# A change to a kernel

A Trainium2 kernel in raw Bass. Each change is traced through the code before it is run; then its result is given, and at the end why.

## The inputs

The reference program's inputs, by name, type and shape:

~~~text
x: float32 [64, 64, 288]
cond_1152: float32 [64, 288]
L0_cond_w_qkv: float32 [288, 864]
L0_cond_b_qkv: float32 [864]
L0_cond_w_proj: float32 [288, 288]
L0_cond_b_proj: float32 [288]
L0_cond_w_fc1: float32 [288, 1152]
L0_cond_b_fc1: float32 [1152]
L0_cond_w_fc2: float32 [1152, 288]
L0_cond_b_fc2: float32 [288]
L0_cond_w_ada: float32 [288, 1728]
L0_cond_b_ada: float32 [1728]
L1_cond_w_adaln: float32 [288, 1728]
L1_cond_b_adaln: float32 [1728]
L1_cond_w_qkv: float32 [288, 864]
L1_cond_b_qkv: float32 [864]
L1_cond_w_proj: float32 [288, 288]
L1_cond_b_proj: float32 [288]
L1_cond_w_gate: float32 [288, 4]
L1_cond_w1: float32 [4, 288, 1152]
L1_cond_b1: float32 [4, 1152]
L1_cond_w2: float32 [4, 1152, 288]
L1_cond_b2: float32 [4, 288]
~~~

## The kernel

This version passes the check below. Parts that the changes do not touch are left out, as marked.

~~~python
import concourse.bass as bass
from concourse import mybir
from contextlib import ExitStack
F32 = mybir.dt.float32
F32R = mybir.dt.float32r
I32 = mybir.dt.int32
ALU = mybir.AluOpType
ACT = mybir.ActivationFunctionType
AX = mybir.AxisListType
P = 128
NSEQ, SEQ, D = 64, 64, 288
HEADS = 16
HD = D // HEADS
HID = 4 * D
EXPERTS = 4
TOKENS = NSEQ * SEQ
TILES = TOKENS // P
BLK = 2 * P
NB = TOKENS // BLK
MCH = HID // P
EPS = 1e-6
# ... lines 22 to 29 stand in the diff
HROWS = P // HG
K_, Q_ = 1, 0
QK_ITEMS = [(q, g) for g in range(HEADS // HG) for q in (K_, Q_)]
NQK = len(QK_ITEMS)
BANK_HEADS = 512 // SEQ
PAIRS = [(0, 0, P), (1, 1, P), (0, 2, P), (1, 3, P), (2, 0, P), (3, 1, P), (4, 4, 3 * TAIL)]
VW = HD + 1
BIAS = 3 * TAIL
W_TAIL = 3 * TAIL + 2
ST_LN1, ST_QK, ST_SCORE, ST_PV, ST_LN2, ST_GATE, ST_ROUTE = range(7)
DEPTH = (ST_LN2, ST_ROUTE)
UP_COLS, DN_COLS = 5 * HID, 2 * MCH * D + D
# ... lines 42 to 44 left out
def piece_at(p):
    return MCH - 1 + 7 * p
def build(nc, x, cond, w_qkv, b_qkv, w_proj, b_proj, w_up, b_up, w_down, b_down, w_ada, b_ada,
          w_gate, out):
    ctx = ExitStack()
    with ctx:
        def sb(name, shape, dt=F32):
            return ctx.enter_context(nc.sbuf_tensor(name, shape, dt))
        def sem(name):
            return ctx.enter_context(nc.semaphore(name))
        X = sb("X", [P, TILES, D])
        hs = [sb(f"hs{i}", [P, 5, MB], F32R) for i in range(2)]
        htok = sb("htok", [P, 8, PAYLOAD])
# ... lines 58 to 60 left out
        gate_bc = sb("gate_bc", [P, 4, D])
        moda_bc = sb("moda_bc", [P, 2, 2 * D])
        modf_bc = sb("modf_bc", [P, 2, 2 * D])
# ... lines 64 to 80 left out
        region = sb("region", [P, EXPERTS])
        ids = sb("ids", [P, TILES, 2])
        beats = sb("beats", [P, 4, EXPERTS, EXPERTS])
# ... lines 84 to 87 left out
        acc = [sb(f"acc{i}", [P, EXPERTS]) for i in range(2)]
        accd = sb("accd", [P, EXPERTS])
        place = sb("place", [P, 4, EXPERTS])
# ... lines 91 to 110 stand in the diff
        barred = sb("barred", [P, NBLK, EXPERTS])
        idx = [sb(f"idx{i}", [P, 4, 2], I32) for i in range(2)]
        own4 = sb("own4", [P, 4, EXPERTS])
        rest4 = sb("rest4", [P, 4, EXPERTS])
        pair = sb("pair", [P, 4, 2])
        pmax = sb("pmax", [P, 4])
        euler = sb("euler", [P, 4, 2])
        psum4 = sb("psum4", [P, 4])
        cw = [sb(f"cw{i}", [P, 4]) for i in range(2)]
        base = (nc.sbuf_base + 31) // 32 * 32
        top = nc.sbuf_usable_end
        class Region:
            def __init__(self, at):
                self.at = at
            def take(self, name, shape, dt=F32):
# ... lines 126 to 130 left out
                assert self.at <= top, (name, self.at, top)
                return t
        ctx.enter_context(nc.sbuf_tensor("fence", [P, (top - base) // 4 - 32], F32))
# ... lines 134 to 136 left out
        up = [Region(up_at[i]).take(f"up{i}", [P, 5, HID], F32R) for i in range(2)]
# ... lines 138 to 170 left out
        gel = [r.take(f"gel{i}", [P, MB]) for i in range(3)]
        gelu_hi = [r.take(f"gelu_hi{i}", [P, MB], F32R) for i in range(3)]
        gelu_lo = [r.take(f"gelu_lo{i}", [P, MB], F32R) for i in range(3)]
# ... lines 174 to 187 left out
        gate_f = [nc.dram_tensor(f"gate_f{l}", (NSEQ, D), F32).ap() for l in range(LAYERS)]
# ... lines 189 to 191 left out
        rows1 = nc.dram_tensor("rows1", (SLOT_BLOCKS * MB, PAYLOAD), F32).ap()
        total = nc.dram_tensor("total", (TOKENS + MB, D), F32).ap()
# ... lines 194 to 197 left out
        scores = ctx.enter_context(nc.psum_tensor("scores", [P, 1024], F32))
        probT_ps = ctx.enter_context(nc.psum_tensor("probT_ps", [P, 1024], F32))
        gemm = [ctx.enter_context(nc.psum_tensor(f"gemm{i}", [P, 512], F32)) for i in range(2)]
        tbank = [ctx.enter_context(nc.psum_tensor(f"tbank{i}", [P, 512], F32)) for i in range(2)]
        logits_ps = [probT_ps[:, 512 * t + 3 * P:512 * t + 3 * P + EXPERTS] for t in range(2)]
        prefix_ps, count_ps = scores[:, 512:512 + 4 * EXPERTS], scores[:, 544:544 + EXPERTS]
        up_ps = [scores[:, 0:MB], scores[:, MB:2 * MB]]
# ... lines 205 to 211 left out
        w1_in, wdn_in, out_done = map(sem, ("w1_in", "wdn_in", "out_done"))
# ... lines 213 to 217 left out
        const_done, route_const, silu_done, silu_mm, silu_sb = map(sem, (
# ... lines 219 to 234 left out
        lg_mm, lg_sb, route, chosen, px_mm, px_sb, pos_done, table_step, table_done = map(sem, (
            "lg_mm", "lg_sb", "route", "chosen", "px_mm", "px_sb", "pos_done", "table_step", "table_done"))
        def seven(pe, dst, stationary, moving, w_first, tail=3 * TAIL):
            for n, (ws, xs, rows) in enumerate(PAIRS[:-1] + [(4, 4, tail)]):
                a, b = (ws, xs) if w_first else (xs, ws)
                mm = pe.matmul(dst, stationary(a, rows), moving(b, rows),
                               start=(n == 0), stop=(n == len(PAIRS) - 1))
            return mm
# ... lines 243 to 275 left out
        def split_w1_lo(dve, ph, c):
# ... lines 277 to 283 left out
            low = w[2 * TAIL:3 * TAIL, 4, cs]
# ... lines 285 to 343 left out
        def store_ada1(sp):
# ... lines 345 to 349 left out
            sp.dma_start(gate_f[1], ada[1][:, 5 * D:6 * D]).then_inc(gates_out[1], 16)
# ... lines 351 to 374 left out
        def route_constants(pool):
            def triangle(out_ap, pattern, start, across):
                pool.affine_select(out=out_ap, in_=out_ap, compare_op=ALU.is_ge, fill=0.0,
                                   base=start, pattern=pattern, channel_multiplier=across).then_inc(route_const, 1)
            def ramp(n, out_ap, pattern, start, across=0):
                pool.wait_ge(route_const, n)
                pool.iota(out_ap, pattern, base=start, channel_multiplier=across,
                          allow_small_or_imprecise_dtypes=True).then_inc(route_const, 1)
# ... lines 383 to 403 stand in the diff
            pool.wait_ge(route_const, n + 9)
        def init_blank(pool):
            pool.wait_ge(ada_mm, 6)
            pool.memset(blank[:, :, :], 0.0).then_inc(blank_done, 1)
            pool.wait_ge(blank_done, 1)
            pool.iota(blank[:, :, EXPERTS], [[P, 4]], base=TOKENS, channel_multiplier=1,
                      allow_small_or_imprecise_dtypes=True).then_inc(blank_done, 1)
            pool.wait_ge(blank_done, 2)
        def start_scalar(act):
# ... lines 413 to 415 left out
            for i in range(2):
                for t in range(2):
                    act.activation(hs[i][BIAS:W_TAIL, 4, t * P:(t + 1) * P], ones[BIAS:W_TAIL, :], ACT.Copy).then_inc(h_one, 1)
# ... lines 419 to 429 left out
        def start_vector(dve):
            dve.memset(scT[TAIL:TAIL + 1, 2, :], 1.0).then_inc(silu_sb, 1)
# ... lines 432 to 434 left out
            dve.tensor_copy(scT[0:TAIL, 2, :], scores[0:TAIL, 2 * NSEQ:3 * NSEQ]).then_inc(silu_sb, 1)
            for n in range(3):
                dve.wait_ge(ada_mm, n + 1)
                src = tbank[n % 2][0:NSEQ, 0:D]
                if n == 1:
                    dve.tensor_scalar(ada_part(n), src, 1.0, None, ALU.add).then_inc(ada_sb, 1)
# ... lines 441 to 444 left out
        def ge(eng, s, value):
            if value > 0:
                eng.wait_ge(s, value)
# ... lines 448 to 467 left out
        def attention(l):
# ... lines 469 to 489 left out
            with nc.Block() as block:
# ... lines 491 to 620 left out
                def _(act):
# ... lines 622 to 634 left out
                    def high(dst, bank, t, done):
                        ts = slice(t * P, (t + 1) * P)
# ... lines 637 to 716 left out
                def _(dve):
                    def low(dst, bank, t, done):
                        ts = slice(t * P, (t + 1) * P)
# ... lines 720 to 787 left out
                    def link(op):
                        op.then_inc(route, 1)
                        linked[0] += 1
                        dve.wait_ge(route, linked[0])
                    def rank(q):
                        i, full = q % 2, [P, 4, EXPERTS, EXPERTS]
                        dve.wait_ge(lg_sb, 4 * q + 4)
                        lg = htok[:, 4 * (q % 2):4 * (q % 2) + 4, 0:EXPERTS]
# ... lines 796 to 803 left out
                        link(dve.tensor_tensor(choice[i][:, :, :, :], rankv[:, :, :].unsqueeze(1).to_broadcast(pairs),
                                               rank_of[:, :, :].unsqueeze(2).to_broadcast(pairs), ALU.is_equal))
                        link(dve.tensor_tensor(sel[i][:, :, :], choice[i][:, 0, :, :], choice[i][:, 1, :, :], ALU.add))
                        link(dve.tensor_reduce(out=accd[:, :], in_=sel[i][:, :, :].rearrange("p t e -> p e t"), axis=AX.X, op=ALU.add))
                        if q:
                            dve.tensor_tensor(acc[i][:, :], acc[1 - i][:, :], accd[:, :], ALU.add).then_inc(chosen, 1)
                        else:
                            dve.tensor_copy(acc[i][:, :], accd[:, :]).then_inc(chosen, 1)
                    def rows_of(q):
                        i, pairs = q % 2, [P, 2, 4, EXPERTS]
                        dve.wait_ge(px_mm, q + 1)
                        dve.tensor_tensor(place[:, :, :], prefix_ps.rearrange("p (t e) -> p t e", e=EXPERTS),
                                          region[:, :].unsqueeze(1).to_broadcast([P, 4, EXPERTS]), ALU.add).then_inc(px_sb, 1)
                        dve.wait_ge(px_sb, q + 1)
                        link(dve.tensor_tensor(where[:, :, :, :], choice[i][:, :, :, :],
                                               place[:, :, :].unsqueeze(1).to_broadcast(pairs), ALU.mult))
                        link(dve.tensor_reduce(out=posf[:, :, :], in_=where[:, :, :, :], axis=AX.X, op=ALU.add))
                        dve.tensor_copy(pos[:, :, 4 * q:4 * q + 4], posf[:, :, :]).then_inc(pos_done, 1)
                    def block_table():
                        done = [0]
                        def link2(op):
# ... lines 825 to 849 stand in the diff
                        if b is not None:
                            if l == 0 and b == 0 and t == 0:
# ... lines 852 to 854 left out
                            res = tbank[t][:, 0:HEADS * VW].rearrange("p (h d) -> p h d", d=VW)
                            dve.reciprocal(rden[t][:, :], res[:, :, HD]).then_inc(o_rec, 1)
                            dve.wait_ge(o_rec, 2 * L + 2 * b + t + 1)
                            ge(dve, ot_mm, 2 * L + 2 * (b - 1) + t + 1)
                            dve.tensor_tensor(o[t][:, :].rearrange("p (h d) -> p h d", d=HD), res[:, :, 0:HD],
                                              rden[t][:, :].unsqueeze(2).to_broadcast([P, HEADS, HD]), ALU.mult).then_inc(o_norm, 1)
# ... lines 861 to 904 left out
                    bias = w5[BIAS:W_TAIL, 4, :]
# ... lines 906 to 921 left out
                def _(pe):
# ... lines 923 to 1010 left out
                    def values(s, t):
                        b = at(s, ST_QK)
                        if b is not None:
                            ts = slice(t * P, (t + 1) * P)
# ... lines 1015 to 1068 left out
                    def projection(s):
                        b = at(s, ST_PV)
                        if b is not None:
                            for t in range(2):
                                ts = slice(t * P, (t + 1) * P)
# ... lines 1074 to 1103 left out
        f1_mm = [sem(f"f1_mm{l}") for l in range(LAYERS)]
        f2_mm = [sem(f"f2_mm{l}") for l in range(LAYERS)]
        gelu_sb = [sem(f"gelu_sb{l}") for l in range(LAYERS)]
        g_hi = [sem(f"g_hi{l}") for l in range(LAYERS)]
        g_lo = [sem(f"g_lo{l}") for l in range(LAYERS)]
        z_bias = [sem(f"z_bias{l}") for l in range(LAYERS)]
        z_gate = [sem(f"z_gate{l}") for l in range(LAYERS)]
        rt_mm = [sem(f"rt_mm{l}") for l in range(LAYERS)]
        m_hi = [sem(f"m_hi{l}") for l in range(LAYERS)]
        m_lo = [sem(f"m_lo{l}") for l in range(LAYERS)]
        rows_in = [[sem(f"rows_in{l}{i}") for i in range(2)] for l in range(LAYERS)]
# ... lines 1115 to 1120 left out
        idx_done, cw_in, pw_in, pw_done, cw_step, cw_done, g_in, add_done = map(sem, (
            "idx_done", "cw_in", "pw_in", "pw_done", "cw_step", "cw_done", "g_in", "add_done"))
        def load_slot_up(sp, i, e):
            one = bass.ds(e, 1)
            sp.dma_start(up[i][:, 0:4, :].bitcast(F32).rearrange("p s n -> p (s n)"),
                         up_d[one, :, :].rearrange("o p n -> p (o n)")).then_inc(upw_in[i], 16)
            sp.dma_start(up[i][0:3 * TAIL, 4, :].bitcast(F32),
                         upt_d[one, :, :].rearrange("o p n -> p (o n)")).then_inc(upw_in[i], 16)
            sp.dma_start(bup[i][:, :], bup_d[one, :, :].rearrange("o p n -> p (o n)")).then_inc(upw_in[i], 16)
# ... lines 1130 to 1135 stand in the diff
            if is_up(p):
                return 64 * (p // 2 + 1) + ((96 if h else 16) if p == PIECES - 1 else 0)
            return (32 if h else 16) * (p // 2 + 1)
        def half_out(p, h):
            return (32 if is_up(p) else 48 if h else 32) * (p // 2 + 1)
        def split_steps(p, c):
            return 12 * ((p + 1) // 2) + 5 * (p // 2) + ((2 if is_up(p) else 1) * min(c, 6 if is_up(p) else 5))
# ... lines 1143 to 1148 stand in the diff
                p, c = divmod(n - piece_at(0), 7)
                return (p, c) if p < PIECES and c < 6 and (is_up(p) or DN_SLICES[c]) else None
            with nc.Block() as block:
                @block.sync
                def _(sp):
# ... lines 1154 to 1161 stand in the diff
                    def gates(b):
                        for half in range(2):
                            sp.dma_start(gate_bc[half * SEQ:(half + 1) * SEQ, :, :],
                                         by_half(gate_f[0], 4 * b, 4, half)).then_inc(zgate_in, 16)
                    def load_half(p, h):
# ... lines 1167 to 1169 left out
                        if is_up(p):
# ... lines 1171 to 1174 left out
                            for w, a, z, to in parts:
                                n = z - a
                                sp.dma_start(upraw[1][:, 2:4, to:to + n],
                                             w[0:2 * P, a:z].rearrange("(s p) n -> p s n", p=P)).then_inc(p_in[0][h], 16)
                                for c in range(3):
                                    sp.dma_start(wrawC[c * TAIL:(c + 1) * TAIL, to:to + n], w[2 * P:D, a:z]).then_inc(p_in[0][h], 16)
                                if e == EXPERTS:
                                    row = (b_proj[1] if to >= 3 * D else b_qkv[1])[a:z]
                                    sp.dma_start(wrawC[BIAS:W_TAIL, to:to + n],
                                                 row.unsqueeze(0).to_broadcast([2, n])).then_inc(p_in[0][h], 16)
                        else:
# ... lines 1186 to 1189 left out
                            if h:
                                sp.dma_start(dnraw[1][:, DB:DB + D], b_down[1 + e].unsqueeze(0).to_broadcast([P, D])).then_inc(p_in[1][h], 16)
                    def store_half(p, h):
                        e = p // 2
                        sp.wait_ge(p_lo, split_steps(p, 3 * h + 3))
                        if is_up(p):
                            cs = slice(h * HID // 2, (h + 1) * HID // 2)
                            sp.dma_start(up_d[e].rearrange("p (s n) -> p s n", n=HID)[:, :, cs],
                                         up[1][:, 0:4, cs].bitcast(F32)).then_inc(p_out[0][h], 16)
# ... lines 1199 to 1205 left out
                    if l == 0:
# ... lines 1207 to 1214 left out
                        for n in range(N):
                            b, m = divmod(n, MCH)
                            if m == 4 and b:
                                sp.wait_ge(z_gate[l], 4 * b)
                                gates(b)
                            if m == 0 and 1 <= b < nblk - 1:
                                sp.wait_ge(m_lo[l], 3 * b)
                                load_rows(b + 1, (b + 1) * MB)
# ... lines 1223 to 1231 left out
                    else:
                        sp.wait_ge(total_out, 16 * NB)
                        for i in range(4):
                            sp.wait_ge(put[i], 64 * NB // 4)
# ... lines 1236 to 1243 stand in the diff
                                sp.wait_ge(cw_in, b - 1)
                            load_rows(b, r0)
                            if b >= 2:
                                sp.wait_ge(f1_mm[l], MCH * (b - 1))
# ... lines 1248 to 1261 stand in the diff
                        for b in range(nblk):
                            for t in range(4):
                                pool.wait_ge(z_gate[l], 4 * b + t + 1)
                                pool.tensor_tensor(X[:, 4 * b + t, :], X[:, 4 * b + t, :], y[:, t, :], ALU.add).then_inc(x_mlp, 1)
# ... lines 1266 to 1308 stand in the diff
                            cs = slice(c * HID // 6, (c + 1) * HID // 6)
                            act.activation(up[1][:, 0:2, cs], upraw[1][:, 2:4, cs], ACT.Copy).then_inc(p_hi, 1)
                            rows = W_TAIL if p == PIECES - 1 else 3 * TAIL
                            act.activation(up[1][0:rows, 4, cs], wrawC[0:rows, cs], ACT.Copy).then_inc(p_hi, 1)
                        else:
                            act.activation(dn_hi(1, *DN_SLICES[c]), dn_raw(1, *DN_SLICES[c]), ACT.Copy).then_inc(p_hi, 1)
# ... lines 1315 to 1319 left out
                    for n in range(N):
                        b, m = divmod(n, MCH)
                        act.wait_ge(f1_mm[l], n + 1)
                        ge(act, g_lo[l], n - 2)
# ... lines 1324 to 1330 stand in the diff
                            rows_hi(b + 1, m - 4)
                        if piece_of(n):
                            split_hi(*piece_of(n))
# ... lines 1334 to 1346 stand in the diff
                            cs = slice(c * HID // 6, (c + 1) * HID // 6)
                            dve.tensor_tensor(up[1][:, 2:4, cs], upraw[1][:, 2:4, cs], up[1][:, 0:2, cs].bitcast(F32),
                                              ALU.subtract).then_inc(p_lo, 1)
                            low = up[1][2 * TAIL:3 * TAIL, 4, cs]
                            dve.tensor_tensor(low, wrawC[2 * TAIL:3 * TAIL, cs], low.bitcast(F32), ALU.subtract).then_inc(p_lo, 1)
                        else:
                            ms = DN_SLICES[c]
# ... lines 1354 to 1377 stand in the diff
                    def link(op):
                        op.then_inc(cw_step, 1)
# ... lines 1380 to 1406 stand in the diff
                        dve.wait_ge(table_done, 3)
                        row_logits(0)
# ... lines 1409 to 1418 stand in the diff
                            dve.tensor_tensor(dn_lo(0, m, m + 1), dn_raw(0, m, m + 1), dn_hi(0, m, m + 1).bitcast(F32),
                                              ALU.subtract).then_inc(wd_lo, 1)
# ... lines 1421 to 1440 stand in the diff
                        i, bank = b % 2, tbank[k % 2]
                        if k == 0:
                            pe.wait_ge(rows_in[l][i], 16 * (b // 2 + 1))
                            ge(pe, m_lo[l], 3 * b)
                        if k == 1:
# ... lines 1446 to 1452 stand in the diff
                        mm.then_inc(rt_mm[l], 1)
                    def rows_up(n):
                        b, m = divmod(n, MCH)
                        i = b % 2 if l else 0
                        if m == 0:
                            pe.wait_ge(m_lo[l], 3 * b + 3)
# ... lines 1459 to 1466 stand in the diff
                        if m == 0 and l:
                            pe.wait_ge(dnw_in[i], 16 * (b // 2 + 1))
# ... lines 1469 to 1478 stand in the diff
                            mm.then_inc(f2_mm[l], 1)
                    if l == 0:
# ... lines 1481 to 1483 left out
                    for n in range(N):
                        b, m = divmod(n, MCH)
                        rows_up(n)
                        if 4 <= m < 7 and b + 1 < nblk:
# ... lines 1488 to 1496 left out
def kernel(x, cond_1152, L0_cond_w_qkv, L0_cond_b_qkv, L0_cond_w_proj, L0_cond_b_proj, L0_cond_w_fc1,
# ... lines 1498 to 1505 left out
    def given(name, a, shape=None):
# ... lines 1507 to 1510 left out
        return nc.dram_tensor(name, a.shape, mybir.dt.from_np(a.dtype), kind="ExternalInput").ap()
# ... lines 1512 to 1536 left out
~~~

## The check

Each version is built for the chip and then run in the instruction-level simulator with its race detector on. The run must end, and the outputs must be finite and agree with the reference within bounds. A version can fail by a data race, a semaphore race, a deadlock, NaN or inf, wrong values, a read of memory that it has not written, or a refusal by the build. The simulator fills memory that was never written with NaN and refuses most reads of bytes that still belong to an earlier tile.

## Change 1, to the kernel above

~~~diff
--- before.py
+++ after.py
@@ -22,8 +22,17 @@
 LAYERS = 2
 TAIL = D - 2 * P
 MB = 4 * P
-MLP_BLOCKS = (TOKENS // MB, 2 * TOKENS // MB + EXPERTS - 1)
-SLOT_BLOCKS = EXPERTS * TOKENS // MB + 1
+LARGE, SMALLB = 13, 9
+STRIDE = TOKENS + MB
+SLOT_BLOCKS = EXPERTS * STRIDE // MB + 1
+UNIT = 2 * P
+NBLK = LARGE + SMALLB
+ENTRY = [x for k in range(8) for x in (LARGE + k, k)] + list(range(8, LARGE)) + [LARGE + 8]
+assert sorted(ENTRY) == list(range(NBLK))
+TILES_OF = ([4] * (TOKENS // MB), [4 if e < LARGE else 2 for e in ENTRY])
+MLP_BLOCKS = tuple(len(t) for t in TILES_OF)
+TILES_TO = tuple([sum(t[:b]) for b in range(len(t) + 1)] for t in TILES_OF)
+LATE = 3
 H0 = EXPERTS + 2
 PAYLOAD = H0 + D
 HG = 4
@@ -91,20 +100,23 @@
         where = sb("where", [P, 2, 4, EXPERTS])
         posf = sb("posf", [P, 2, 4])
         pos = sb("pos", [P, 2, TILES], I32)
-        NBLK = MLP_BLOCKS[1]
-        steps_of = sb("steps_of", [P, 7])
-        jminus = sb("jminus", [P, NBLK, 3])
+        steps_of = sb("steps_of", [P, 2, 8])
         jidx = sb("jidx", [P, NBLK])
-        ecount = sb("ecount", [P, 3])
-        etri = sb("etri", [P, 3, EXPERTS])
-        more = sb("more", [P, EXPERTS, 7])
-        nmore = sb("nmore", [P, EXPERTS])
-        pre = sb("pre", [P, 3, EXPERTS])
-        first = sb("first", [P, 3])
-        firstj = sb("firstj", [P, 3])
+        etri = sb("etri", [P, EXPERTS, EXPERTS])
+        more = sb("more", [P, EXPERTS, 8])
+        nfull = sb("nfull", [P, EXPERTS])
+        pre = sb("pre", [P, EXPERTS, EXPERTS])
+        ends = sb("ends", [P, EXPERTS + 1])
+        nlarge = sb("nlarge", [P, EXPERTS])
+        left = sb("left", [P, EXPERTS])
+        nsmall = sb("nsmall", [P, EXPERTS])
+        sends = sb("sends", [P, EXPERTS])
+        bounds = sb("bounds", [P, NBLK, 3])
+        behind = sb("behind", [P, LARGE, EXPERTS])
+        nbehind = sb("nbehind", [P, LARGE])
+        unused = sb("unused", [P, SMALLB])
         reached = sb("reached", [P, NBLK, 5])
         eidx = sb("eidx", [P, NBLK])
-        base_of = beats[:, :, :, :].rearrange("p t i j -> p (t i j)")[:, 0:3 * NBLK].rearrange("p (j e) -> p j e", e=3)
         kidx = sb("kidx", [P, NBLK])
         table = sb("table", [P, 2, NBLK], I32)
         onehot = sb("onehot", [P, NBLK, EXPERTS])
@@ -383,21 +395,23 @@
             pool.memset(earlier[:, :], 1.0).then_inc(route_const, 1)
             pool.memset(below[:, :, :], 1.0).then_inc(route_const, 1)
             pool.memset(etri[:, :, :], 1.0).then_inc(route_const, 1)
+            pool.memset(ends[:, 0:1], 0.0).then_inc(route_const, 1)
+            pool.memset(ends[:, EXPERTS:EXPERTS + 1], float(LARGE)).then_inc(route_const, 1)
             pool.memset(reached[:, :, 0:1], 1.0).then_inc(route_const, 1)
             pool.memset(reached[:, :, 4:5], 0.0).then_inc(route_const, 1)
             pool.memset(euler[:, :, :], 2.718281828459045).then_inc(route_const, 1)
-            n = 6
+            n = 8
             pool.wait_ge(route_const, n)
             triangle(earlier[:, :], [[1, P]], -1, -1)
             triangle(below[:, :, :], [[1, EXPERTS], [-1, EXPERTS]], -1, 0)
-            triangle(etri[:, :, :], [[1, 3], [-1, EXPERTS]], 0, 0)
+            triangle(etri[:, :, :], [[1, EXPERTS], [-1, EXPERTS]], 0, 0)
             n += 3
             ramp(n, rank_of[:, :, :], [[1, 2], [1, EXPERTS]], 1 - EXPERTS)
-            ramp(n + 1, region[:, :], [[TOKENS, EXPERTS]], 0)
-            ramp(n + 2, steps_of[:, :], [[MB, 7]], MB)
-            ramp(n + 3, jminus[:, :, :], [[1, NBLK], [-1, 3]], -1)
-            ramp(n + 4, jidx[:, :], [[1, NBLK]], 0)
-            ramp(n + 5, ecount[:, :], [[1, 3]], 1)
+            ramp(n + 1, region[:, :], [[STRIDE, EXPERTS]], 0)
+            ramp(n + 2, steps_of[:, 0, :], [[MB, 8]], MB)
+            ramp(n + 3, steps_of[:, 1, :], [[UNIT, 8]], 0)
+            ramp(n + 4, jidx[:, 0:LARGE], [[1, LARGE]], 0)
+            ramp(n + 5, jidx[:, LARGE:NBLK], [[1, SMALLB]], 0)
             ramp(n + 6, ids[:, :, 0], [[P, TILES]], 0, 1)
             ramp(n + 7, ids[0:SEQ, :, 1], [[2, TILES]], 0)
             ramp(n + 8, ids[SEQ:P, :, 1], [[2, TILES]], 1)
@@ -825,25 +839,43 @@
                             op.then_inc(table_step, 1)
                             done[0] += 1
                             dve.wait_ge(table_step, done[0])
-                        cnt = count_ps
-                        link2(dve.tensor_tensor(more[:, :, :], cnt.unsqueeze(2).to_broadcast([P, EXPERTS, 7]),
-                                                steps_of[:, :].unsqueeze(1).to_broadcast([P, EXPERTS, 7]), ALU.is_gt))
-                        link2(dve.tensor_reduce(out=nmore[:, :], in_=more[:, :, :], axis=AX.X, op=ALU.add))
-                        link2(dve.tensor_tensor(pre[:, :, :], nmore[:, :].unsqueeze(1).to_broadcast([P, 3, EXPERTS]), etri[:, :, :], ALU.mult))
-                        link2(dve.tensor_reduce(out=first[:, :], in_=pre[:, :, :], axis=AX.X, op=ALU.add))
-                        link2(dve.tensor_tensor(reached[:, :, 1:4], jminus[:, :, :],
-                                                first[:, :].unsqueeze(1).to_broadcast([P, NBLK, 3]), ALU.is_ge))
-                        link2(dve.tensor_tensor(firstj[:, :], first[:, :], ecount[:, :], ALU.add))
+                        cnt, counts = count_ps, [P, EXPERTS, 8]
+                        large, small = slice(0, LARGE), slice(LARGE, NBLK)
+                        link2(dve.tensor_tensor(more[:, :, :], cnt.unsqueeze(2).to_broadcast(counts),
+                                                steps_of[:, 0, :].unsqueeze(1).to_broadcast(counts), ALU.is_ge))
+                        link2(dve.tensor_reduce(out=nfull[:, :], in_=more[:, :, :], axis=AX.X, op=ALU.add))
+                        link2(dve.tensor_tensor(pre[:, 0:3, :], nfull[:, :].unsqueeze(1).to_broadcast([P, 3, EXPERTS]), etri[:, 0:3, :], ALU.mult))
+                        link2(dve.tensor_reduce(out=ends[:, 1:EXPERTS], in_=pre[:, 0:3, :], axis=AX.X, op=ALU.add))
+                        link2(dve.tensor_scalar(ends[:, 1:EXPERTS], ends[:, 1:EXPERTS], float(LARGE), None, ALU.min))
+                        link2(dve.tensor_tensor(nlarge[:, :], ends[:, 1:EXPERTS + 1], ends[:, 0:EXPERTS], ALU.subtract))
+                        link2(dve.scalar_tensor_tensor(out=left[:, :], in0=nlarge[:, :], scalar=-float(MB), in1=cnt,
+                                                       op0=ALU.mult, op1=ALU.add))
+                        link2(dve.tensor_tensor(more[:, :, :], left[:, :].unsqueeze(2).to_broadcast(counts),
+                                                steps_of[:, 1, :].unsqueeze(1).to_broadcast(counts), ALU.is_gt))
+                        link2(dve.tensor_reduce(out=nsmall[:, :], in_=more[:, :, :], axis=AX.X, op=ALU.add))
+                        link2(dve.tensor_scalar(nsmall[:, 0:1], nsmall[:, 0:1], 1.0, None, ALU.max))
+                        link2(dve.tensor_tensor(pre[:, :, :], nsmall[:, :].unsqueeze(1).to_broadcast([P, EXPERTS, EXPERTS]), etri[:, :, :], ALU.mult))
+                        link2(dve.tensor_reduce(out=sends[:, :], in_=pre[:, :, :], axis=AX.X, op=ALU.add))
+                        link2(dve.tensor_copy(bounds[:, large, :], ends[:, 1:EXPERTS].unsqueeze(1).to_broadcast([P, LARGE, 3])))
+                        link2(dve.tensor_copy(bounds[:, small, :], sends[:, 0:3].unsqueeze(1).to_broadcast([P, SMALLB, 3])))
+                        link2(dve.tensor_tensor(reached[:, :, 1:4], jidx[:, :].unsqueeze(2).to_broadcast([P, NBLK, 3]),
+                                                bounds[:, :, :], ALU.is_ge))
                         link2(dve.tensor_reduce(out=eidx[:, :], in_=reached[:, :, 1:4], axis=AX.X, op=ALU.add))
-                        link2(dve.tensor_tensor(base_of[:, :, :], reached[:, :, 1:4],
-                                                firstj[:, :].unsqueeze(1).to_broadcast([P, NBLK, 3]), ALU.mult))
-                        link2(dve.tensor_reduce(out=kidx[:, :], in_=base_of[:, :, :], axis=AX.X, op=ALU.max))
+                        link2(dve.tensor_tensor(bounds[:, :, :], bounds[:, :, :], reached[:, :, 1:4], ALU.mult))
+                        link2(dve.tensor_reduce(out=kidx[:, :], in_=bounds[:, :, :], axis=AX.X, op=ALU.max))
                         link2(dve.tensor_tensor(kidx[:, :], jidx[:, :], kidx[:, :], ALU.subtract))
-                        link2(dve.tensor_scalar(kidx[:, :], kidx[:, :], float(TOKENS // MB), float(MB), ALU.min, ALU.mult))
-                        dve.scalar_tensor_tensor(out=table[:, 0, :], in0=eidx[:, :], scalar=float(TOKENS), in1=kidx[:, :],
-                                                 op0=ALU.mult, op1=ALU.add).then_inc(table_done, 1)
+                        link2(dve.tensor_tensor(onehot[:, :, :], reached[:, :, 0:4], reached[:, :, 1:5], ALU.subtract))
+                        link2(dve.tensor_tensor(behind[:, :, :], onehot[:, large, :], nsmall[:, :].unsqueeze(1).to_broadcast([P, LARGE, EXPERTS]), ALU.mult))
+                        link2(dve.tensor_reduce(out=nbehind[:, :], in_=behind[:, :, :], axis=AX.X, op=ALU.add))
+                        link2(dve.scalar_tensor_tensor(out=kidx[:, large], in0=kidx[:, large], scalar=float(MB // UNIT), in1=nbehind[:, :],
+                                                       op0=ALU.mult, op1=ALU.add))
+                        link2(dve.scalar_tensor_tensor(out=kidx[:, :], in0=eidx[:, :], scalar=float(STRIDE // UNIT), in1=kidx[:, :],
+                                                       op0=ALU.mult, op1=ALU.add))
+                        link2(dve.tensor_tensor(unused[:, :], jidx[:, small], sends[:, 3:4].to_broadcast([P, SMALLB]), ALU.is_ge))
+                        link2(dve.scalar_tensor_tensor(out=kidx[:, small], in0=unused[:, :], scalar=float(EXPERTS * STRIDE // UNIT), in1=kidx[:, small],
+                                                       op0=ALU.mult, op1=ALU.max))
+                        dve.tensor_scalar(table[:, 0, :], kidx[:, :], float(UNIT), None, ALU.mult).then_inc(table_done, 1)
                         dve.tensor_copy(table[:, 1, :], eidx[:, :]).then_inc(table_done, 1)
-                        link2(dve.tensor_tensor(onehot[:, :, :], reached[:, :, 0:4], reached[:, :, 1:5], ALU.subtract))
                         dve.tensor_scalar(barred[:, :, :], onehot[:, :, :], -3.0e38, None, ALU.mult).then_inc(table_done, 1)
                     def values_norm(s, t):
                         b = at(s, ST_PV)
@@ -1130,6 +1162,8 @@
         def load_slot_dn(sp, i, e):
             sp.dma_start(dn[i][:, :].bitcast(F32),
                          dn_d[bass.ds(e, 1), :, :].rearrange("o p n -> p (o n)")).then_inc(dnw_in[i], 16)
+        def gates_of(b, t):
+            return modf_bc[:, t // 2, t % 2 * D:(t % 2 + 1) * D] if b % 2 else gate_bc[:, t, :]
         def is_up(p):
             return p % 2 == 0
         def half_in(p, h):
@@ -1143,6 +1177,10 @@
         def mlp(l):
             nblk = MLP_BLOCKS[l]
             N = nblk * MCH
+            tiles, to = TILES_OF[l], TILES_TO[l]
+            def downs(n):
+                b, m = divmod(n, MCH)
+                return MCH * to[b] + (tiles[b] * m if b < nblk else 0)
             def piece_of(n):
                 if l or n < piece_at(0):
                     return None
@@ -1154,8 +1192,8 @@
                     def load_rows(b, r0):
                         i = b % 2
                         if l:
-                            sp.dma_start(htok[:, 4 * i:4 * i + 4, 0:PAYLOAD],
-                                         rows1[bass.ds(r0, MB), :].rearrange("(t p) c -> p t c", p=P)).then_inc(rows_in[l][i], 16)
+                            sp.dma_start(htok[:, 4 * i:4 * i + tiles[b], 0:PAYLOAD],
+                                         rows1[bass.ds(r0, tiles[b] * P), :].rearrange("(t p) c -> p t c", p=P)).then_inc(rows_in[l][i], 16)
                         else:
                             sp.dma_start(htok[:, 4 * i:4 * i + 4, H0:PAYLOAD],
                                          rows0[r0:r0 + MB, :].rearrange("(t p) c -> p t c", p=P)).then_inc(rows_in[l][i], 16)
@@ -1236,8 +1274,9 @@
                         load_rows(0, 0)
                         sp.wait_ge(table_done, 3)
                         for b in range(1, nblk):
-                            r0 = sp.value_load(table[0:1, 0, b:b + 1], min_val=0, max_val=(SLOT_BLOCKS - 1) * MB)
-                            e = sp.value_load(table[0:1, 1, b:b + 1], min_val=0, max_val=EXPERTS - 1)
+                            j = ENTRY[b]
+                            r0 = sp.value_load(table[0:1, 0, j:j + 1], min_val=0, max_val=(SLOT_BLOCKS - 1) * MB)
+                            e = sp.value_load(table[0:1, 1, j:j + 1], min_val=0, max_val=EXPERTS - 1)
                             if b >= 2:
                                 sp.wait_ge(m_lo[l], 3 * (b - 1))
                                 sp.wait_ge(idx_done, b - 1)
@@ -1248,14 +1287,15 @@
                                 sp.wait_ge(gelu_sb[l], MCH * (b - 1))
                             load_slot_up(sp, b % 2, e)
                             if b >= 2:
-                                sp.wait_ge(f2_mm[l], 4 * MCH * (b - 1))
-                                sp.wait_ge(z_bias[l], 4 * (b - 1))
+                                sp.wait_ge(f2_mm[l], MCH * to[b - 1])
+                                sp.wait_ge(z_bias[l], to[b - 1])
                             load_slot_dn(sp, b % 2, e)
-                        sp.wait_ge(add_done, 64 * nblk)
+                        sp.wait_ge(add_done, 16 * to[nblk - LATE])
                         for q in range(4):
                             rs = slice(q * TOKENS // 4, (q + 1) * TOKENS // 4)
                             sp.dma_start(out[rs, :], total[rs, :]).then_inc(out_done, 16)
                         sp.wait_ge(out_done, 64)
+                        sp.wait_ge(add_done, 16 * to[nblk])
                 @block.gpsimd
                 def _(pool):
                     if l == 0:
@@ -1266,43 +1306,54 @@
                         return
                     def power(b):
                         pool.wait_ge(pw_in, b + 1)
-                        pool.tensor_tensor(pair[:, :, :], euler[:, :, :], pair[:, :, :], ALU.pow).then_inc(pw_done, 1)
+                        nt = tiles[b]
+                        pool.tensor_tensor(pair[:, 0:nt, :], euler[:, 0:nt, :], pair[:, 0:nt, :], ALU.pow).then_inc(pw_done, 1)
                     def fetch_gates(b):
                         pool.wait_ge(idx_done, b + 1)
-                        ge(pool, z_gate[l], 4 * b)
-                        for t in range(4):
+                        ge(pool, z_gate[l], to[max(0, b - 1)])
+                        for t in range(tiles[b]):
                             pool.indirect_dma_start(
-                                out=gate_bc[:, t, :], out_offset=None, in_=gate_f[1],
+                                out=gates_of(b, t), out_offset=None, in_=gate_f[1],
                                 in_offset=bass.IndirectOffsetOnAxis(ap=idx[b % 2][:, t, 1:2], axis=0)).then_inc(g_in, 16)
-                        pool.wait_ge(g_in, 64 * (b + 1))
+                        pool.wait_ge(g_in, 16 * to[b + 1])
                     def add_rows(b):
-                        for t in range(4):
-                            pool.wait_ge(z_gate[l], 4 * b + t + 1)
-                            pool.indirect_dma_start(
-                                out=total, out_offset=bass.IndirectOffsetOnAxis(ap=idx[b % 2][:, t, 0:1], axis=0),
-                                in_=y[:, t, :], in_offset=None, compute_op=ALU.add).then_inc(add_done, 16)
-                        pool.wait_ge(add_done, 64 * (b + 1))
+                        late = b >= nblk - LATE
+                        if b == nblk - LATE:
+                            pool.wait_ge(out_done, 64)
+                        for t in range(tiles[b]):
+                            pool.wait_ge(z_gate[l], to[b] + t + 1)
+                            token = bass.IndirectOffsetOnAxis(ap=idx[b % 2][:, t, 0:1], axis=0)
+                            if late:
+                                pool.indirect_dma_start(
+                                    out=out, out_offset=token, in_=y[:, t, :], in_offset=None, compute_op=ALU.add,
+                                    bounds_check=TOKENS - 1, oob_is_err=False).then_inc(add_done, 16)
+                            else:
+                                pool.indirect_dma_start(
+                                    out=total, out_offset=token, in_=y[:, t, :], in_offset=None,
+                                    compute_op=ALU.add).then_inc(add_done, 16)
+                        pool.wait_ge(add_done, 16 * to[b + 1])
                     power(0)
+                    fetch_gates(0)
                     for b in range(nblk):
                         if b:
                             add_rows(b - 1)
-                        fetch_gates(b)
                         if b + 1 < nblk:
                             power(b + 1)
+                            fetch_gates(b + 1)
                     add_rows(nblk - 1)
                 @block.scalar
                 def _(act):
                     act.activation(warm[:, 1:2], mhalf[:, 1:2], ACT.Gelu_apprx_tanh)
                     def rows_hi(b, k):
-                        i = b % 2
+                        i, cols = b % 2, tiles[b] * P
                         if k == 0:
                             ge(act, f1_mm[l], MCH * (b - 1))
                         act.wait_ge(rt_mm[l], 3 * b + k + 1)
                         if k < 2:
-                            act.activation(hs[i][:, k, :], tbank[k][:, :], ACT.Copy).then_inc(m_hi[l], 1)
+                            act.activation(hs[i][:, k, 0:cols], tbank[k][:, 0:cols], ACT.Copy).then_inc(m_hi[l], 1)
                         else:
-                            act.activation(hs[i][0:TAIL, 4, :], tbank[0][0:TAIL, :], ACT.Copy).then_inc(m_hi[l], 1)
-                            act.activation(hs[i][2 * TAIL:3 * TAIL, 4, :], tbank[0][0:TAIL, :], ACT.Copy).then_inc(m_hi[l], 1)
+                            act.activation(hs[i][0:TAIL, 4, 0:cols], tbank[0][0:TAIL, 0:cols], ACT.Copy).then_inc(m_hi[l], 1)
+                            act.activation(hs[i][2 * TAIL:3 * TAIL, 4, 0:cols], tbank[0][0:TAIL, 0:cols], ACT.Copy).then_inc(m_hi[l], 1)
                     def split_hi(p, c):
                         act.wait_ge(p_in[p % 2][c // 3], half_in(p, c // 3))
                         if is_up(p):
@@ -1324,7 +1375,8 @@
                         if l and m == 0:
                             act.wait_ge(upw_in[b % 2], 48 * (b // 2 + 1))
                         bias = bup[b % 2] if l else bup_first
-                        act.activation(gel[n % 3][:, :], up_ps[n % 2], ACT.Gelu_apprx_tanh, bias=bias[:, m:m + 1]).then_inc(gelu_sb[l], 1)
+                        cols = slice(0, tiles[b] * P)
+                        act.activation(gel[n % 3][:, cols], up_ps[n % 2][:, cols], ACT.Gelu_apprx_tanh, bias=bias[:, m:m + 1]).then_inc(gelu_sb[l], 1)
                         if l == 0 and b == 0:
                             act.activation(dn_hi(0, m, m + 1), dn_raw(0, m, m + 1), ACT.Copy).then_inc(wd_hi, 1)
                         if 4 <= m < 7 and b + 1 < nblk:
@@ -1334,13 +1386,13 @@
                 @block.vector
                 def _(dve):
                     def rows_lo(b, k):
-                        i = b % 2
+                        i, cols = b % 2, tiles[b] * P
                         dve.wait_ge(m_hi[l], 4 * b + (k + 1 if k < 2 else 4))
                         if k < 2:
-                            dve.tensor_tensor(hs[i][:, 2 + k, :], tbank[k][:, :], hs[i][:, k, :].bitcast(F32), ALU.subtract).then_inc(m_lo[l], 1)
+                            dve.tensor_tensor(hs[i][:, 2 + k, 0:cols], tbank[k][:, 0:cols], hs[i][:, k, 0:cols].bitcast(F32), ALU.subtract).then_inc(m_lo[l], 1)
                         else:
-                            low = hs[i][TAIL:2 * TAIL, 4, :]
-                            dve.tensor_tensor(low, tbank[0][0:TAIL, :], hs[i][0:TAIL, 4, :].bitcast(F32), ALU.subtract).then_inc(m_lo[l], 1)
+                            low = hs[i][TAIL:2 * TAIL, 4, 0:cols]
+                            dve.tensor_tensor(low, tbank[0][0:TAIL, 0:cols], hs[i][0:TAIL, 4, 0:cols].bitcast(F32), ALU.subtract).then_inc(m_lo[l], 1)
                     def split_lo(p, c):
                         dve.wait_ge(p_hi, split_steps(p, c + 1))
                         if is_up(p):
@@ -1354,24 +1406,26 @@
                             dve.tensor_tensor(dn_lo(1, *ms), dn_raw(1, *ms), dn_hi(1, *ms).bitcast(F32), ALU.subtract).then_inc(p_lo, 1)
                     def add_bias(b):
                         if l:
-                            ge(dve, add_done, 64 * b)
+                            ge(dve, add_done, 16 * to[b])
                         else:
                             ge(dve, x_mlp, 4 * b)
                         db = dn[b % 2][:, DB:DB + D].bitcast(F32) if l else dnraw[0][:, DB:DB + D]
-                        for t in range(4):
-                            dve.wait_ge(f2_mm[l], 4 * (MCH * b + MCH - 1) + t + 1)
+                        for t in range(tiles[b]):
+                            dve.wait_ge(f2_mm[l], downs(MCH * b + MCH - 1) + t + 1)
                             dve.tensor_tensor(y[:, t, :], down_ps[t], db, ALU.add).then_inc(z_bias[l], 1)
-                    def weigh(b, t0):
+                            if b == nblk - 1:
+                                weigh(b, (t,))
+                    def weigh(b, ts):
                         if l:
-                            dve.wait_ge(g_in, 64 * (b + 1))
+                            dve.wait_ge(g_in, 16 * to[b + 1])
                             dve.wait_ge(cw_done, b + 1)
                         else:
                             dve.wait_ge(zgate_in, 32 * (b + 1))
-                        for t in (t0, t0 + 1):
-                            dve.wait_ge(z_bias[l], 4 * b + t + 1)
+                        for t in ts:
+                            dve.wait_ge(z_bias[l], to[b] + t + 1)
                             if l:
                                 dve.scalar_tensor_tensor(out=y[:, t, :], in0=y[:, t, :], scalar=cw[b % 2][:, t:t + 1],
-                                                         in1=gate_bc[:, t, :], op0=ALU.mult, op1=ALU.mult).then_inc(z_gate[l], 1)
+                                                         in1=gates_of(b, t), op0=ALU.mult, op1=ALU.mult).then_inc(z_gate[l], 1)
                             else:
                                 dve.tensor_tensor(y[:, t, :], y[:, t, :], gate_bc[:, t, :], ALU.mult).then_inc(z_gate[l], 1)
                     steps_done = [0]
@@ -1380,27 +1434,28 @@
                         steps_done[0] += 1
                         dve.wait_ge(cw_step, steps_done[0])
                     def row_logits(b):
-                        i, full = b % 2, [P, 4, EXPERTS]
-                        meta = htok[:, 4 * i:4 * i + 4, :]
+                        i, nt, j = b % 2, tiles[b], ENTRY[b]
+                        full = [P, nt, EXPERTS]
+                        meta = htok[:, 4 * i:4 * i + nt, :]
                         dve.wait_ge(rows_in[l][i], 16 * (b // 2 + 1))
-                        ge(dve, add_done, 64 * (b - 1))
-                        dve.tensor_copy(idx[i][:, :, :], meta[:, :, EXPERTS:H0]).then_inc(idx_done, 1)
+                        ge(dve, add_done, 16 * to[max(0, b - 1)])
+                        dve.tensor_copy(idx[i][:, 0:nt, :], meta[:, :, EXPERTS:H0]).then_inc(idx_done, 1)
                         lg = meta[:, :, 0:EXPERTS]
-                        link(dve.tensor_tensor(own4[:, :, :], lg, onehot[:, b, :].unsqueeze(1).to_broadcast(full), ALU.mult))
-                        dve.tensor_tensor(rest4[:, :, :], lg, barred[:, b, :].unsqueeze(1).to_broadcast(full), ALU.add).then_inc(cw_in, 1)
+                        link(dve.tensor_tensor(own4[:, 0:nt, :], lg, onehot[:, j, :].unsqueeze(1).to_broadcast(full), ALU.mult))
+                        dve.tensor_tensor(rest4[:, 0:nt, :], lg, barred[:, j, :].unsqueeze(1).to_broadcast(full), ALU.add).then_inc(cw_in, 1)
                         ge(dve, pw_done, b)
-                        link(dve.tensor_reduce(out=pair[:, :, 0], in_=own4[:, :, :], axis=AX.X, op=ALU.add))
+                        link(dve.tensor_reduce(out=pair[:, 0:nt, 0], in_=own4[:, 0:nt, :], axis=AX.X, op=ALU.add))
                         dve.wait_ge(cw_in, b + 1)
-                        link(dve.tensor_reduce(out=pair[:, :, 1], in_=rest4[:, :, :], axis=AX.X, op=ALU.max))
-                        link(dve.tensor_reduce(out=pmax[:, :], in_=pair[:, :, :], axis=AX.X, op=ALU.max))
-                        dve.tensor_tensor(pair[:, :, :], pair[:, :, :], pmax[:, :].unsqueeze(2).to_broadcast([P, 4, 2]),
+                        link(dve.tensor_reduce(out=pair[:, 0:nt, 1], in_=rest4[:, 0:nt, :], axis=AX.X, op=ALU.max))
+                        link(dve.tensor_reduce(out=pmax[:, 0:nt], in_=pair[:, 0:nt, :], axis=AX.X, op=ALU.max))
+                        dve.tensor_tensor(pair[:, 0:nt, :], pair[:, 0:nt, :], pmax[:, 0:nt].unsqueeze(2).to_broadcast([P, nt, 2]),
                                           ALU.subtract).then_inc(pw_in, 1)
                     def row_weights(b):
-                        i = b % 2
+                        i, nt = b % 2, tiles[b]
                         dve.wait_ge(pw_done, b + 1)
-                        link(dve.tensor_reduce(out=psum4[:, :], in_=pair[:, :, :], axis=AX.X, op=ALU.add))
-                        link(dve.reciprocal(pmax[:, :], psum4[:, :]))
-                        dve.tensor_tensor(cw[i][:, :], pair[:, :, 0], pmax[:, :], ALU.mult).then_inc(cw_done, 1)
+                        link(dve.tensor_reduce(out=psum4[:, 0:nt], in_=pair[:, 0:nt, :], axis=AX.X, op=ALU.add))
+                        link(dve.reciprocal(pmax[:, 0:nt], psum4[:, 0:nt]))
+                        dve.tensor_tensor(cw[i][:, 0:nt], pair[:, 0:nt, 0], pmax[:, 0:nt], ALU.mult).then_inc(cw_done, 1)
                     for k in range(3):
                         rows_lo(0, k)
                     if l:
@@ -1409,10 +1464,12 @@
                     for n in range(N):
                         b, m = divmod(n, MCH)
                         dve.wait_ge(gelu_sb[l], n + 1)
-                        ge(dve, f2_mm[l], 4 * (n - 2))
-                        dve.tensor_copy(gelu_hi[n % 3][:, :], gel[n % 3][:, :]).then_inc(g_hi[l], 1)
+                        if n > 2:
+                            dve.wait_ge(f2_mm[l], downs(n - 2))
+                        cols = slice(0, tiles[b] * P)
+                        dve.tensor_copy(gelu_hi[n % 3][:, cols], gel[n % 3][:, cols]).then_inc(g_hi[l], 1)
                         dve.wait_ge(g_hi[l], n + 1)
-                        dve.tensor_tensor(gelu_lo[n % 3][:, :], gel[n % 3][:, :], gelu_hi[n % 3][:, :].bitcast(F32),
+                        dve.tensor_tensor(gelu_lo[n % 3][:, cols], gel[n % 3][:, cols], gelu_hi[n % 3][:, cols].bitcast(F32),
                                           ALU.subtract).then_inc(g_lo[l], 1)
                         if l == 0 and b == 0:
                             dve.wait_ge(wd_hi, m + 1)
@@ -1421,20 +1478,16 @@
                         if b and m == 1:
                             add_bias(b - 1)
                         if b and m in (2, 3):
-                            weigh(b - 1, 2 * (m - 2))
+                            weigh(b - 1, range(2 * (m - 2), min(2 * (m - 1), tiles[b - 1])))
                         if 4 <= m < 7 and b + 1 < nblk:
                             rows_lo(b + 1, m - 4)
-                        if l and n == 1:
-                            row_weights(0)
+                        if l and m == 5:
+                            row_weights(b)
                         if l and m == 7 and b + 1 < nblk:
                             row_logits(b + 1)
-                        if l and m == 8 and b + 1 < nblk:
-                            row_weights(b + 1)
                         if piece_of(n):
                             split_lo(*piece_of(n))
                     add_bias(nblk - 1)
-                    weigh(nblk - 1, 0)
-                    weigh(nblk - 1, 2)
                 @block.tensor
                 def _(pe):
                     def rows_T(b, k):
@@ -1446,7 +1499,7 @@
                             ge(pe, m_lo[l], 3 * b - 1)
                         if k == 2:
                             pe.wait_ge(m_lo[l], 3 * b + 1)
-                        for t in range(4):
+                        for t in range(tiles[b]):
                             row = htok[:, 4 * i + t, H0:]
                             n = P if k < 2 else TAIL
                             mm = pe.transpose(bank[0:n, t * P:(t + 1) * P], row[:, k * P:k * P + n], ident[:, :])
@@ -1459,8 +1512,9 @@
                             if l:
                                 pe.wait_ge(upw_in[i], 48 * (b // 2 + 1))
                         ge(pe, gelu_sb[l], n - 1)
-                        seven(pe, up_ps[n % 2], lambda s, r: up[i][0:r, s, m * P:(m + 1) * P],
-                              lambda s, r: hs[b % 2][0:r, s, :], True).then_inc(f1_mm[l], 1)
+                        cols = slice(0, tiles[b] * P)
+                        seven(pe, up_ps[n % 2][:, cols], lambda s, r: up[i][0:r, s, m * P:(m + 1) * P],
+                              lambda s, r: hs[b % 2][0:r, s, cols], True).then_inc(f1_mm[l], 1)
                     def rows_down(n):
                         b, m = divmod(n, MCH)
                         i = b % 2 if l else 0
@@ -1469,10 +1523,10 @@
                         pe.wait_ge(g_lo[l], n + 1)
                         if l == 0 and b == 0:
                             pe.wait_ge(wd_lo, m + 1)
-                        for t in range(4):
+                        for t in range(tiles[b]):
                             ts = slice(t * P, (t + 1) * P)
-                            if m == 0:
-                                ge(pe, z_bias[l], 4 * (b - 1) + t + 1)
+                            if m == 0 and b:
+                                pe.wait_ge(z_bias[l], to[b - 1] + min(t + 1, tiles[b - 1]))
                             for q, (a, w) in enumerate(((gelu_hi, dn_hi), (gelu_hi, dn_lo), (gelu_lo, dn_hi))):
                                 mm = pe.matmul(down_ps[t], a[n % 3][:, ts], w(i, m, m + 1),
                                                start=(m == 0 and q == 0), stop=(m == MCH - 1 and q == 2))
~~~

### Trace

1. Hunks in order.
 - Constants: `STRIDE` 4608, `SLOT_BLOCKS` 37, `UNIT` 256, `NBLK` 22, `ENTRY`, `TILES_OF`, `TILES_TO`, `LATE`.
 - SBUF: `jminus`, `ecount`, `first`, `firstj`, `nmore`, `base_of` go; `nfull`, `ends`, `nlarge`, `left`, `nsmall`, `sends`, `bounds`, `behind`, `nbehind`, `unused` come.
 - `route_constants`: two more memsets, altered ramps, `route_const`.
 - `block_table`: new arithmetic, `table_step`, `table_done`, a second read of `count_ps`.
 - `gates_of`: odd blocks use `modf_bc`. `downs`: a count for `f2_mm`.
 - SP: short row loads, `ENTRY` lookup, waits by `to`, early copy of `total` to `out`.
 - Pool: gates fetched a block ahead, the last three blocks added into `out`.
 - ACT, DVE, PE: columns and tiles cut to `tiles[b]`; `row_weights` moved to m == 5; the last `weigh` put inside `add_bias`.

2. Constants by hand. MCH = 1152/128 = 9. `ENTRY` = 13,0,14,1,...,20,7,8,...,12,21, which is 22 entries and a permutation. Tiles in layer 1 are 2,4 eight times, then 4 five times, then 2. `to` = 0,2,6,8,12,...,48 (b=16),52,56,60,64,68,70. For layer 0 it is 4b, so every layer 0 count equals the old one.

3. Space. The touched tensors take 1884 bytes before (NBLK was 19) and 2564 after, plus padding. Growth is under 1 KiB. The total cannot be formed, since most allocations are left out.

4. `route_const`. The memsets are earlier, below, etri, two of `ends`, two of `reached`, and euler: 8, and `n = 8`. Three triangles give 11, nine ramps wait on 11 to 19 and the last wait is 20. The counts close inside pool. Any wait of another engine on this semaphore stands in omitted lines. All of `ends` is covered: columns 0 and 4 by memset, 1 to 3 by the reduce. `steps_of` and `jidx` are covered by two ramps each.

5. Are 13 large and 9 small blocks always enough? The counts sum to 8192. The remainders mod 512 sum to a multiple of 512 that is at most 2044, so at most 1536; hence sum of floor(cnt/512) >= 13. All 13 large blocks are therefore full, and the last expert's `LARGE - ends[3]` never exceeds its own full count. What is left is 8192 - 6656 = 1536 = 6*256, so the ceilings sum to at most 9. If expert 0 has nothing left, the `max` with 1 adds one and the other three reach at most 8, so 9 again. Capacity closes.

6. Row addresses. Small blocks stand first in a region, large ones behind at `kidx*2 + nbehind` units. Example: counts 2048 each. `nfull` = 4, `ends` = 0,4,8,12,13; `left` = 0,0,0,1536; `nsmall` = 1,0,0,6; `sends` = 1,1,1,7. Large j=0 has expert 0 and unit 1, row 256: rows 256 to 2303 are read, and small 0 reads 0 to 255, covering 2048. Large j=12 has expert 3, unit 54+0+6=60: rows 1536 to 2047 of the region; small j=1 to 6 cover 0 to 1535. Small 7 and 8 are unused: max(72, 54+...) = 72, row 18432, exactly `(SLOT_BLOCKS - 1) * MB`. Region end: at most 4096+256 < 4608. Block 0 is `ENTRY[0]` = 13, small 0, always expert 0 and row 0 because of the `max`, so the fixed `load_rows(0, 0)` agrees.

7. Blank rows carry ids 4096 + offset mod 512. A large block starting at a 256 offset wraps as 256..511, 0..255, so ids inside it stay distinct. The fill of `rows1` itself stands in omitted lines; its size follows `SLOT_BLOCKS` in the printed allocation, no more can be said.

8. `block_table` hazards. Every op but the last three goes through `link2`, which waits for completion; this matters because the Trainium skill's VectorE page says the drain does not make a same-engine read-after-write safe. `table` row 0, row 1 and `barred` read linked `kidx`, `eidx`, `onehot`; `table_done` still reaches 3. Does the later read of `count_ps` meet PE writing `up_ps[1]` in the same bank? `rows_up(0)` waits `m_lo >= 3`, incremented by DVE after `block_table` in its queue, whose links have waited. Closed. The new `scalar_tensor_tensor` has a single PSUM input, which is legal.

9. `f2_mm` counts. PE increments once per tile, `tiles[b]` per n. At n=3 DVE waits `downs(1)` = 2, chunk 0 finished, freeing `gelu_hi[0]`. At n=10 it waits `downs(8)` = 16, chunks 0 to 7. At the end `add_bias(21)` waits `downs(197)+t+1` = 9*68+16+t+1 = 629, 630; the total is 9*70 = 630. Good. SP waits `MCH*to[b-1]`, blocks up to b-2, before reusing slot b%2.

10. PSUM reuse. For b=1 (4 tiles after 2), t=2 waits `z_bias >= 0 + min(3,2)` = 2; banks 2 and 3 are untouched before. For b=3, t=3 waits to[2]+2 = 8, which includes block 1's four biases. A small block after a large one waits for its own t. Closed. Columns 0:256 are written by the transposes, read by ACT and DVE into `hs`, used by PE, gelu and `rows_down`: nothing reads 256:512 in a small block.

11. Pool order: `power(0)`, `fetch_gates(0)`, then per b: `add_rows(b-1)`, `power(b+1)`, `fetch_gates(b+1)`. `power(1)` needs `row_logits(1)` at n=7; DVE until then needs only `power(0)` for `row_weights(0)` at n=5. Middle, block 10: `row_weights(10)` needs `power(10)`, issued after `add_rows(8)`, whose z_gate came in block 9. `row_logits(11)` waits for adds through block 9, whose `weigh` is at m=2,3 of block 10. No cycle.

12. Buffers. `fetch_gates(b)` waits z_gate `to[b-1]`, so block b-2, the last reader of the same gate buffer, is finished. `idx[b%2]` is rewritten after adds `to[b-1]`, again b-2. `pair` is written in `row_logits(b+1)` at m=7, after `row_weights(b)` at m=5, and held until m=5 of the next block. `cw` alternates, and `weigh(b-2)` precedes in block b-1.

13. Is `modf_bc` free for block 1's gates? The DMA waits `idx_done >= 2`, DVE at n=7 in mlp(1), after loaded rows from all puts. Its attention readers are omitted, but any on DVE, or feeding the routed rows, is ordered by this chain. `[P,2,2D]` holds four D slices exactly.

14. `g_in` and `add_done`: pool waits for the full count of a block before it issues the next, so a partial completion of a later block cannot meet an earlier wait. This heeds the DMA page's warning in the Trainium skill about DMAs sharing a semaphore.

15. The tail. SP waits `add_done >= 960`, blocks 0 to 18, copies, reaches `out_done` 64. Pool in `add_rows(19)` waits 64. Could SP be stuck on loading block 21? It needs `m_lo` 60, `idx_done` 20, `cw_in` 20, `f2_mm` 9*64 and `z_bias` 64, all of block 19. `add_bias(19)` needs adds through 18 only, so none depends on `add_rows(19)`. No cycle. Late adds go to `out` only after the copy landed; blank ids >= 4096 are dropped by `bounds_check=TOKENS - 1`. Rows within a block are distinct, blocks are serialised, and SP finally waits 16*70. This respects the accumulate rule, since each read-modify-write is behind the earlier write's semaphore.

16. The last `weigh` per tile: `add_bias(21)` waits adds through 20, writes y[t], then `weigh` waits `z_bias` to[21]+t+1, `g_in` 1120 and `cw_done` 22; `fetch_gates(21)` is in iteration 20, before `add_rows(20)`. In layer 0 the last block waits `zgate_in` 256, loaded on `z_gate` 28. Closed. With a small block, m=3 gives `range(2, 2)`, empty and harmless.

17. Weighing: no fault was found. The riskiest new access is the accumulate into `out`, closed by `pool.wait_ge(out_done, 64)`. Unclosed are omitted lines that may wait on `route_const` or fill `rows1`. The forecast is a pass.

Verdict before the run: it passes the check (chance of passing: 84 in 100).

### Result

The version passed the check. It also gave the right result on a Trainium2 chip.

## Why change 1 passed

A near version read memory that it had not written, or went out of bounds:

~~~text
RuntimeError: Attempt to read data for sbuf tensor pair (id: 81) accessed memory that's partially uninitialized
~~~

From that version to this one:

~~~diff
--- before.py
+++ after.py
@@ -1307,5 +1307,6 @@
                     def power(b):
                         pool.wait_ge(pw_in, b + 1)
-                        pool.tensor_tensor(pair[:, :, :], euler[:, :, :], pair[:, :, :], ALU.pow).then_inc(pw_done, 1)
+                        nt = tiles[b]
+                        pool.tensor_tensor(pair[:, 0:nt, :], euler[:, 0:nt, :], pair[:, 0:nt, :], ALU.pow).then_inc(pw_done, 1)
                     def fetch_gates(b):
                         pool.wait_ge(idx_done, b + 1)
~~~

Layer 1 now opens with a short block. `ENTRY[0]` is 13, not below `LARGE`, so `tiles[0]` is 2. In `row_logits(0)` the writes to `pair` cover only `0:nt`, that is tiles 0 and 1 of a `[P, 4, 2]` tensor. The easiest place to break was its reader on Pool: `power(0)` runs before block 1, the first four-tile block, has written the other half.

The line that holds is `pool.tensor_tensor(pair[:, 0:nt, :], euler[:, 0:nt, :], pair[:, 0:nt, :], ALU.pow)` with `nt = tiles[b]`. Its read matches what the two reduces and the subtraction wrote, and `row_weights` also reads only `0:nt`.

The near version differs in that line alone. It read `pair[:, :, :]`, and its run stopped with "sbuf tensor pair" "partially uninitialized". The message names the tensor. That the read is the one in `power(0)` follows from the code. In the earlier kernel the full read was covered, since `row_logits` wrote all four tiles each time.

The rule comes from the check and the message: a read of never-written bytes by an instruction like this `tensor_tensor` is refused. The semaphores did not matter here, because `pw_in` orders the engines but cannot fill tiles 2 and 3.

The trace in hindsight. The forecast was right, but no step tested the access that the near version breaks. Step 12 follows `pair` only for reuse, and step 10's coverage check stops at the 256:512 columns; the slice in `power` is never quoted. Steps 5, 6, 9, 11 and 15 close capacity, addresses, counts and the tail, and their numbers recount correctly.

Step 10 is false in "banks 2 and 3 are untouched before": layer 0 runs four tiles per block and writes `down_ps[2]` and `down_ps[3]`; they are untouched only within layer 1's `mlp`.

Step 7, and "Rows within a block are distinct" in step 15, rest on the left-out fill of `rows1`; step 13 partly on left-out readers of `modf_bc`. The pass settles these doubts and the left-out waits on `route_const` for the input that was run.

To carry over. When a change makes blocks of unequal size share one buffer, and the first block is a short one, compare every reader's slice on every engine with what that first block has written, not only the semaphore counts.
